# Mixer: reordering of the first convolution tap around the decay exponentials on ScalarE, and of the output-accumulation evacuations on VectorE

A Trainium2 kernel in raw Bass, reviewed for correctness before it was run.

## The reference

~~~python
import numpy as np
import jax
import jax.numpy as jnp
def _softmax(x, axis=-1):
    return jax.nn.softmax(x, axis=axis)
def _gelu(x):
    return jax.nn.gelu(x, approximate=True)
def _silu(x):
    return jax.nn.silu(x)
def _sigmoid(x):
    return jax.nn.sigmoid(x)
def _layernorm(x, axis=-1, eps=1e-05):
    m = jnp.mean(x, axis=axis, keepdims=True)
    v = jnp.var(x, axis=axis, keepdims=True)
    return (x - m) / jnp.sqrt(v + eps)
def _scatter_add(tgt, idx, src, axis=0):
    return tgt.at[idx].add(src)
def _segment_sum(src, seg, n):
    return jax.ops.segment_sum(src, seg, n)
kernel_name = 'mk_hybrid_d1_jaxref_r8_484a71'
def setup_inputs(seed: int=0):
    np.random.seed(seed)
    _w = jnp.asarray
    def _L0_attn_a_setup():
        import jax, jax.numpy as jnp
        import numpy as np
        N_HEAD = 32
        ROPE_BASE = 10000.0
        def _rope_cos_sin(T, n_elem, dtype):
            theta = 1.0 / ROPE_BASE ** (jnp.arange(0, n_elem, 2, dtype=dtype) / n_elem)
            seq_idx = jnp.arange(T, dtype=dtype)
            idx_theta = jnp.outer(seq_idx, theta)
            idx_theta2 = jnp.concatenate([idx_theta, idx_theta], axis=-1)
            return (jnp.cos(idx_theta2), jnp.sin(idx_theta2))
        def _apply_rope(x, cos, sin):
            d2 = x.shape[-1] // 2
            rot = jnp.concatenate([-x[..., d2:], x[..., :d2]], axis=-1)
            return x * cos + rot * sin
        key = jax.random.key(seed)
        k1, k2, k3, k4 = jax.random.split(key, 4)
        B, T, C = (1, 256, 512)
        s_in = 1.0 / np.sqrt(C)
        return {'x': jax.random.normal(k1, (B, T, C), jnp.float32), 'w_attn': jax.random.normal(k2, (3 * C, C), jnp.float32) * s_in, 'w_proj': jax.random.normal(k3, (C, C), jnp.float32) * s_in, 'adapter_wte': jax.random.normal(k4, (10, C), jnp.float32), 'gating': jnp.ones((1,), jnp.float32)}
    _L0_attn_a_in = _L0_attn_a_setup()
    def _L0_attn_b_setup():
        import jax, jax.numpy as jnp
        import numpy as np
        B_, L_, HID = (1, 256, 512)
        H, P, N, G, K, CS = (128, 64, 128, 8, 4, 32)
        INTER = H * P
        CONV = INTER + 2 * G * N
        PROJ = INTER + CONV + H
        GS = INTER // G
        EPS = 1e-05
        def _ssd(x, A, Bm, Cm, Dp, dt, dt_bias):
            b, l = x.shape[:2]
            nc = l // CS
            dt = jax.nn.softplus(dt + dt_bias)
            dt = jnp.clip(dt, 0.0, None)
            dA = dt * A
            rep = H // G
            Bh = jnp.repeat(Bm, rep, axis=2)
            Ch = jnp.repeat(Cm, rep, axis=2)
            xc = x.reshape(b, nc, CS, H, P)
            Bc = Bh.reshape(b, nc, CS, H, N)
            Cc = Ch.reshape(b, nc, CS, H, N)
            dtc = dt.reshape(b, nc, CS, H)
            cum = jnp.cumsum(dA.reshape(b, nc, CS, H), axis=2)
            Ldec = jnp.exp(cum[:, :, :, None, :] - cum[:, :, None, :, :])
            mask = jnp.tril(jnp.ones((CS, CS), bool))
            Ldec = jnp.where(mask[None, None, :, :, None], Ldec, 0.0)
            scores = jnp.einsum('bcihn,bcjhn->bcijh', Cc, Bc) * Ldec * dtc[:, :, None, :, :]
            y_intra = jnp.einsum('bcijh,bcjhp->bcihp', scores, xc)
            dlast = jnp.exp(cum[:, :, -1:, :] - cum)
            states = jnp.einsum('bcjh,bcjhn,bcjhp->bchpn', dtc * dlast, Bc, xc)
            cdec = jnp.exp(cum[:, :, -1, :])
            def step(s, inp):
                st, dc = inp
                return (dc[:, :, None, None] * s + st, s)
            s0 = jnp.zeros((b, H, P, N), x.dtype)
            _, prev = jax.lax.scan(step, s0, (jnp.moveaxis(states, 1, 0), jnp.moveaxis(cdec, 1, 0)))
            prev = jnp.moveaxis(prev, 0, 1)
            y_inter = jnp.einsum('bcihn,bchpn->bcihp', Cc * jnp.exp(cum)[..., None], prev)
            y = (y_intra + y_inter).reshape(b, l, H, P) + Dp[None, None, :, None] * x
            return y
        key = jax.random.key(seed)
        ks = jax.random.split(key, 5)
        s = 0.02
        return {'input_states': jax.random.normal(ks[0], (B_, L_, HID), jnp.float32), 'in_proj_w': jax.random.normal(ks[1], (PROJ, HID), jnp.float32) * s, 'conv_w': jax.random.normal(ks[2], (CONV, 1, K), jnp.float32) * 0.2, 'conv_b': jnp.zeros((CONV,), jnp.float32), 'dt_bias': jnp.ones((H,), jnp.float32), 'A_log': jnp.log(jnp.arange(1, H + 1, dtype=jnp.float32)), 'D': jnp.ones((H,), jnp.float32), 'norm_w': jnp.ones((INTER,), jnp.float32), 'out_w': jax.random.normal(ks[3], (HID, INTER), jnp.float32) * s}
    _L0_attn_b_in = _L0_attn_b_setup()
    def _L0_ffn_setup():
        import jax, jax.numpy as jnp
        import numpy as np
        IN_F = 512
        OUT_F = 512
        N_CLUSTERS = 64
        THRESHOLD = 0.01
        TEMPERATURE = 0.1
        BATCH, SEQ = (4, 256)
        key = jax.random.key(seed)
        k1, k2, k3, k4, k5 = jax.random.split(key, 5)
        s = 1.0 / np.sqrt(IN_F)
        return {'input': jax.random.normal(k1, (BATCH, SEQ, IN_F), dtype=jnp.float32), 'weight': jax.random.normal(k2, (OUT_F, IN_F), dtype=jnp.float32) * s, 'bias': jax.random.uniform(k3, (OUT_F,), dtype=jnp.float32, minval=-s, maxval=s), 'centroids': jax.random.normal(k4, (N_CLUSTERS, IN_F), dtype=jnp.float32) * s, 'assignments': jax.random.randint(k5, (OUT_F,), 0, N_CLUSTERS, dtype=jnp.int32)}
    _L0_ffn_in = _L0_ffn_setup()
    _d = {'L0_attn_a_x': _L0_attn_a_in['x'], 'L0_attn_a_w_attn': _L0_attn_a_in['w_attn'], 'L0_attn_a_w_proj': _L0_attn_a_in['w_proj'], 'L0_attn_a_adapter_wte': _L0_attn_a_in['adapter_wte'], 'L0_attn_a_gating': _L0_attn_a_in['gating'], 'L0_attn_b_in_proj_w': _L0_attn_b_in['in_proj_w'], 'L0_attn_b_conv_w': _L0_attn_b_in['conv_w'], 'L0_attn_b_conv_b': _L0_attn_b_in['conv_b'], 'L0_attn_b_dt_bias': _L0_attn_b_in['dt_bias'], 'L0_attn_b_A_log': _L0_attn_b_in['A_log'], 'L0_attn_b_D': _L0_attn_b_in['D'], 'L0_attn_b_norm_w': _L0_attn_b_in['norm_w'], 'L0_attn_b_out_w': _L0_attn_b_in['out_w'], 'L0_ffn_weight': _L0_ffn_in['weight'], 'L0_ffn_bias': _L0_ffn_in['bias'], 'L0_ffn_centroids': _L0_ffn_in['centroids'], 'L0_ffn_assignments': _L0_ffn_in['assignments']}
    _x0 = _d['L0_attn_a_x']
    _d['L0_attn_a_x'] = jax.random.normal(jax.random.fold_in(jax.random.key(seed), 1), (4, 256, 512), dtype=_x0.dtype)
    del _x0
    return _d
def reference(L0_attn_a_x, L0_attn_a_w_attn, L0_attn_a_w_proj, L0_attn_a_adapter_wte, L0_attn_a_gating, L0_attn_b_in_proj_w, L0_attn_b_conv_w, L0_attn_b_conv_b, L0_attn_b_dt_bias, L0_attn_b_A_log, L0_attn_b_D, L0_attn_b_norm_w, L0_attn_b_out_w, L0_ffn_weight, L0_ffn_bias, L0_ffn_centroids, L0_ffn_assignments):
    def _L0_attn_a_ref(x, w_attn, w_proj, adapter_wte, gating):
        import jax, jax.numpy as jnp
        import numpy as np
        N_HEAD = 32
        ROPE_BASE = 10000.0
        def _rope_cos_sin(T, n_elem, dtype):
            theta = 1.0 / ROPE_BASE ** (jnp.arange(0, n_elem, 2, dtype=dtype) / n_elem)
            seq_idx = jnp.arange(T, dtype=dtype)
            idx_theta = jnp.outer(seq_idx, theta)
            idx_theta2 = jnp.concatenate([idx_theta, idx_theta], axis=-1)
            return (jnp.cos(idx_theta2), jnp.sin(idx_theta2))
        def _apply_rope(x, cos, sin):
            d2 = x.shape[-1] // 2
            rot = jnp.concatenate([-x[..., d2:], x[..., :d2]], axis=-1)
            return x * cos + rot * sin
        B, T, C = x.shape
        H = N_HEAD
        hd = C // H
        qkv = jnp.einsum('btc,oc->bto', x, w_attn)
        q, k, v = jnp.split(qkv, 3, axis=-1)
        q = q.reshape(B, T, H, hd).transpose(0, 2, 1, 3)
        k = k.reshape(B, T, H, hd).transpose(0, 2, 1, 3)
        v = v.reshape(B, T, H, hd).transpose(0, 2, 1, 3)
        cos, sin = _rope_cos_sin(T, hd, x.dtype)
        q = _apply_rope(q, cos, sin)
        k = _apply_rope(k, cos, sin)
        scores = jnp.einsum('bhqd,bhkd->bhqk', q, k) / jnp.sqrt(jnp.asarray(hd, x.dtype))
        causal = jnp.tril(jnp.ones((T, T), bool))
        scores = jnp.where(causal, scores, jnp.asarray(-jnp.inf, x.dtype))
        attn = jax.nn.softmax(scores, axis=-1)
        y = jnp.einsum('bhqk,bhkd->bhqd', attn, v)
        aT = adapter_wte.shape[0]
        prefix = adapter_wte[None]
        aqkv = jnp.einsum('btc,oc->bto', prefix, w_attn)
        _, ak, av = jnp.split(aqkv, 3, axis=-1)
        ak = ak.reshape(1, aT, H, hd).transpose(0, 2, 1, 3)
        av = av.reshape(1, aT, H, hd).transpose(0, 2, 1, 3)
        ascores = jnp.einsum('bhqd,xhkd->bhqk', q, ak) / jnp.sqrt(jnp.asarray(C, x.dtype))
        ascores = gating[0] * jax.nn.softmax(ascores.astype(jnp.float32), axis=-1).astype(q.dtype)
        y = y + jnp.einsum('bhqk,xhkd->bhqd', ascores, av)
        y = y.transpose(0, 2, 1, 3).reshape(B, T, C)
        return jnp.einsum('btc,oc->bto', y, w_proj)
    def _L0_attn_b_ref(input_states, in_proj_w, conv_w, conv_b, dt_bias, A_log, D, norm_w, out_w):
        import jax, jax.numpy as jnp
        import numpy as np
        B_, L_, HID = (1, 256, 512)
        H, P, N, G, K, CS = (128, 64, 128, 8, 4, 32)
        INTER = H * P
        CONV = INTER + 2 * G * N
        PROJ = INTER + CONV + H
        GS = INTER // G
        EPS = 1e-05
        def _ssd(x, A, Bm, Cm, Dp, dt, dt_bias):
            b, l = x.shape[:2]
            nc = l // CS
            dt = jax.nn.softplus(dt + dt_bias)
            dt = jnp.clip(dt, 0.0, None)
            dA = dt * A
            rep = H // G
            Bh = jnp.repeat(Bm, rep, axis=2)
            Ch = jnp.repeat(Cm, rep, axis=2)
            xc = x.reshape(b, nc, CS, H, P)
            Bc = Bh.reshape(b, nc, CS, H, N)
            Cc = Ch.reshape(b, nc, CS, H, N)
            dtc = dt.reshape(b, nc, CS, H)
            cum = jnp.cumsum(dA.reshape(b, nc, CS, H), axis=2)
            Ldec = jnp.exp(cum[:, :, :, None, :] - cum[:, :, None, :, :])
            mask = jnp.tril(jnp.ones((CS, CS), bool))
            Ldec = jnp.where(mask[None, None, :, :, None], Ldec, 0.0)
            scores = jnp.einsum('bcihn,bcjhn->bcijh', Cc, Bc) * Ldec * dtc[:, :, None, :, :]
            y_intra = jnp.einsum('bcijh,bcjhp->bcihp', scores, xc)
            dlast = jnp.exp(cum[:, :, -1:, :] - cum)
            states = jnp.einsum('bcjh,bcjhn,bcjhp->bchpn', dtc * dlast, Bc, xc)
            cdec = jnp.exp(cum[:, :, -1, :])
            def step(s, inp):
                st, dc = inp
                return (dc[:, :, None, None] * s + st, s)
            s0 = jnp.zeros((b, H, P, N), x.dtype)
            _, prev = jax.lax.scan(step, s0, (jnp.moveaxis(states, 1, 0), jnp.moveaxis(cdec, 1, 0)))
            prev = jnp.moveaxis(prev, 0, 1)
            y_inter = jnp.einsum('bcihn,bchpn->bcihp', Cc * jnp.exp(cum)[..., None], prev)
            y = (y_intra + y_inter).reshape(b, l, H, P) + Dp[None, None, :, None] * x
            return y
        b, l, _ = input_states.shape
        proj = input_states @ in_proj_w.T
        gate = proj[..., :INTER]
        xBC = proj[..., INTER:INTER + CONV]
        dt = proj[..., INTER + CONV:]
        xin = jnp.moveaxis(xBC, 1, 2)
        conv = jax.lax.conv_general_dilated(xin, conv_w, (1,), [(K - 1, 0)], dimension_numbers=('NCH', 'OIH', 'NCH'), feature_group_count=CONV)
        xBC = jax.nn.silu(jnp.moveaxis(conv, 1, 2) + conv_b)
        hs = xBC[..., :INTER].reshape(b, l, H, P)
        Bm = xBC[..., INTER:INTER + G * N].reshape(b, l, G, N)
        Cm = xBC[..., INTER + G * N:].reshape(b, l, G, N)
        A = -jnp.exp(A_log)
        y = _ssd(hs, A, Bm, Cm, D, dt, dt_bias).reshape(b, l, INTER)
        g = y * jax.nn.silu(gate)
        gg = g.reshape(b, l, G, GS)
        var = jnp.mean(gg * gg, axis=-1, keepdims=True)
        g = (gg * jax.lax.rsqrt(var + EPS)).reshape(b, l, INTER) * norm_w
        return g @ out_w.T
    def _L0_ffn_ref(input, weight, bias, centroids, assignments):
        import jax, jax.numpy as jnp
        import numpy as np
        IN_F = 512
        OUT_F = 512
        N_CLUSTERS = 64
        THRESHOLD = 0.01
        TEMPERATURE = 0.1
        BATCH, SEQ = (4, 256)
        shape = input.shape
        x = input.reshape(-1, shape[-1])
        dots = jax.nn.softmax(x @ centroids.T / TEMPERATURE, axis=-1)
        hits = dots > THRESHOLD
        query_sel = jnp.any(hits, axis=1)
        cluster_sel = jnp.any(hits, axis=0)
        row_sel = cluster_sel[assignments]
        dense = x @ weight.T + bias
        out = jnp.where(query_sel[:, None] & row_sel[None, :], dense, jnp.zeros((), dense.dtype))
        return out.reshape(*shape[:-1], -1)
    x = L0_attn_a_x
    x = x + _L0_attn_a_ref(_layernorm(x, axis=-1), L0_attn_a_w_attn, L0_attn_a_w_proj, L0_attn_a_adapter_wte, L0_attn_a_gating)
    x = x + _L0_ffn_ref(_layernorm(x, axis=-1), L0_ffn_weight, L0_ffn_bias, L0_ffn_centroids, L0_ffn_assignments)
    x = x + _L0_attn_b_ref(_layernorm(x, axis=-1), L0_attn_b_in_proj_w, L0_attn_b_conv_w, L0_attn_b_conv_b, L0_attn_b_dt_bias, L0_attn_b_A_log, L0_attn_b_D, L0_attn_b_norm_w, L0_attn_b_out_w)
    x = x + _L0_ffn_ref(_layernorm(x, axis=-1), L0_ffn_weight, L0_ffn_bias, L0_ffn_centroids, L0_ffn_assignments)
    return x
_drawn_inputs = setup_inputs
def setup_inputs(seed=0):
    import zlib
    import numpy as np
    out = dict(_drawn_inputs(seed))
    spreads = {'L0_attn_b_conv_b': (0.0, 0.1),
     'L0_attn_b_dt_bias': (1.0, 0.6),
     'L0_attn_b_D': (1.0, 0.2),
     'L0_attn_b_norm_w': (1.0, 0.2)}
    factors = {'L0_attn_b_A_log': 8.0}
    for name, (base, spread) in spreads.items():
        noise = np.random.default_rng([zlib.crc32(name.encode()), seed]).standard_normal(out[name].shape)
        drawn = base * np.exp(spread * noise) if base else spread * noise
        out[name] = jnp.asarray(drawn.astype(out[name].dtype))
    for name, factor in factors.items():
        out[name] = (out[name] * factor).astype(out[name].dtype)
    return out
~~~

## The kernel before

This version passed the check below.

Parts that the change does not touch are left out, as marked.

~~~python
from contextlib import ExitStack
import numpy as np
import concourse.bass as bass
from concourse import mybir
F32 = mybir.dt.float32
F32R = mybir.dt.float32r
BF16 = mybir.dt.bfloat16
I32 = mybir.dt.int32
ALU = mybir.AluOpType
ACT = mybir.ActivationFunctionType
AX = mybir.AxisListType
P = 128
B, T, C = 4, 256, 512
ROWS = B * T
NT = ROWS // P
KT = C // P
EPS = 1e-5
MASKED = -1e30
HEADS, HD = 32, 16
SLOT = 32
HG = HEADS // 4
NPRE = 10
PG = 4
NCL = 64
THRESHOLD = 0.01
TEMPERATURE = 0.1
MH, MP, MN, MG, MK = 128, 64, 128, 8, 4
PAIRS = MH // 2 // MG
NXT = MH * MP // P
GHEADS = MH // MG
BLK = 3 * P
GS = MH * MP // MG
def at_least(engine, semaphore, value):
    if isinstance(value, int) and value <= 0:
        return
    engine.wait_ge(semaphore, value)
# ... lines 37 to 47 left out
def build_layernorm(nc, sh, ctx, tag, bank0, full, into=None):
# ... lines 49 to 51 left out
    ln.stats = ctx.enter_context(nc.sbuf_tensor(tag + "_stats", [P, NT, 6], F32))
    ln.mv = ctx.enter_context(nc.sbuf_tensor(tag + "_mv", [P, NT, 2], F32))
    ln.xn = ctx.enter_context(nc.sbuf_tensor(tag + "_xn", [P, 2, C], F32))
    ln.hi, ln.lo = into or [ctx.enter_context(nc.sbuf_tensor(tag + name, [P, KT, n * P], F32R))
# ... lines 56 to 116 left out
def build_attention(nc, sh, ins):
    with ExitStack() as ctx:
        def sb(name, shape, dt=F32):
            return ctx.enter_context(nc.sbuf_tensor("att_" + name, shape, dt))
# ... lines 121 to 130 left out
        def isb(name, shape, dt=F32):
            return inner.enter_context(nc.sbuf_tensor("att_" + name, shape, dt))
        with inner:
            ln = build_layernorm(nc, sh, inner, "ln1", 6, False)
            NRAW = 2
# ... lines 136 to 166 left out
            def _(pool):
# ... lines 168 to 177 left out
                for n, (c, k) in enumerate(chunks):
                    if k == 0 and c < 2:
                        ln.rstd_pool(pool, c)
                    pool.wait_ge(w_hi_done, n + 1)
# ... lines 182 to 337 left out
        NI = B * HG
# ... lines 339 to 364 left out
        HALVES = 2
# ... lines 366 to 384 left out
        def _(act):
# ... lines 386 to 389 left out
            for i in range(n_steps):
# ... lines 391 to 394 left out
                for stage, t in side.get(i, []):
                    if stage == "a_scores":
                        act.wait_ge(aux_free, first_use[(stage, t)] + 1)
                        act.activation(ea[:, t % 2, :, :], ea[:, t % 2, :, :], ACT.Exp,
                                       scale=4.0 / float(np.sqrt(np.float32(C)))).then_inc(a_exp, 1)
        @block.vector
        def _(dve):
# ... lines 402 to 470 left out
        def _(pe):
# ... lines 472 to 482 left out
            for u, (b, hg, half) in enumerate(units):
                if hg == 0 and half == 0:
                    pe.wait_ge(q_out, 4 * b + 4)
                at_least(pe, maxed, u - 2)
# ... lines 487 to 496 left out
                last.then_inc(scored, 1)
                if hg == HG // 2 and half == 0 and b + 1 < B:
                    turn_batch(b + 1)
            def scores(i):
# ... lines 501 to 578 left out
def build_ffn(nc, sh, ins, tag):
    with ExitStack() as ctx:
        def sb(name, shape, dt=F32):
            return ctx.enter_context(nc.sbuf_tensor(f"{tag}_{name}", shape, dt))
# ... lines 583 to 588 left out
        c_hi, c_lo = sb("c_hi", [P, KT, P], F32R), sb("c_lo", [P, KT, P], F32R)
        bias = sb("bias", [P, C])
        assigned, assigned_f = sb("assigned", [NCL, C], I32), sb("assigned_f", [NCL, C])
        cluster_id = sb("cluster_id", [NCL, 1])
# ... lines 593 to 606 left out
        BANKS = [3, 4, 5, 0, 1]
        block = ctx.enter_context(nc.Block())
        @block.sync
        def _(sp):
# ... lines 611 to 613 left out
            sp.dma_start(assigned[:, :], ins["assignments"].partition_broadcast(NCL)).then_inc(misc, 16)
            sp.dma_start(bias[:, :], ins["ffn_bias"].partition_broadcast(P)).then_inc(misc, 16)
        @block.gpsimd
        def _(pool):
# ... lines 618 to 634 left out
        def _(act):
# ... lines 636 to 643 left out
            act.wait_ge(sm, 2)
            act.activation(prob[:, :, :], prob[:, :, :], ACT.Exp, scale=1.0 / TEMPERATURE).then_inc(ex, 1)
        @block.vector
        def _(dve):
# ... lines 648 to 686 left out
            dve.wait_ge(masked, 1)
            dve.tensor_tensor(bias_m[:, :], mask[:, :], bias[:, :], ALU.mult).then_inc(masked, 1)
            dve.wait_ge(masked, 2)
            for t in range(NT):
# ... lines 691 to 737 left out
LEAD = 5
NEXT = [(kind, k) for k in range(1, PAIRS + 1) for kind in "xg"] + [("b", 0), ("c", 0)]
CONVS = [it for it in NEXT if it[0] != "g"]
RAW = 3
WCOLS = len(CONVS) * (MK + 1) + PAIRS
AUX = ([("out", 0, i) for i in range(2)] + [("cb", b) for b in range(B)] + [("out", 0, i) for i in (2, 3)]
       + [("x", 0, h) for h in range(2)] + [("var", h) for h in range(2)]
       + [(kind, k, i) for k in range(1, PAIRS) for kind, n in (("out", 4), ("x", 2)) for i in range(n)])
AUX_FIRST = [use for use in AUX if use[0] != "var" and (use[0] != "out" or use[1] > 1)]
def stream_order():
# ... lines 748 to 750 left out
    for g in range(MG):
        for kind, k in NEXT:
            gg, kk = (g + 1, 0) if kind in "bc" or k == PAIRS else (g, k)
            if gg < MG:
                order.append(tile[kind](gg, kk))
    return order
def build_mixer(nc, sh, ins):
    with ExitStack() as ctx:
        def sb(name, shape, dt=F32):
            return ctx.enter_context(nc.sbuf_tensor("mix_" + name, shape, dt))
# ... lines 761 to 763 left out
        cum_parts = nc.dram_tensor("cum_parts", (3, MH, ROWS), BF16, kind="Internal").ap()
        xnT_hi = sb("xnT_hi", [P, KT, ROWS], F32R)
        xnT_lo = sb("xnT_lo", [P, KT, ROWS], F32R)
        consts = sb("consts", [P, MG, WCOLS])
        lead_w = sb("lead_w", [P, 3 * (MK + 1)])
        norm_w = sb("norm_w", [P, MG, PAIRS])
        sel = sb("sel", [3 * GHEADS, GHEADS, P], BF16)
        dt_rows = sb("dt_rows", [P, NT, MH])
        ncum_rows = sb("ncum_rows", [P, NT, MH])
        with ExitStack() as inner:
            def isb(name, shape, dt=F32):
                return inner.enter_context(nc.sbuf_tensor("mdt_" + name, shape, dt))
# ... lines 776 to 787 left out
            def _(sp):
# ... lines 789 to 791 left out
                sp.dma_start(consts[:, :, :], ins["consts"]).then_inc(c_in, 16)
                sp.dma_start(lead_w[:, :], ins["lead_w"]).then_inc(c_in, 16)
                sp.dma_start(norm_w[:, :, :], ins["norm_w"]).then_inc(c_in, 16)
                sp.wait_ge(c_in, 5 * 16)
# ... lines 796 to 824 left out
            def _(dve):
# ... lines 826 to 873 left out
                for n in range(4):
                    dve.wait_ge(turned, n + 1)
                    dst, scale = ((dt_rows, 1.0), (ncum_rows, -1.0))[n // 2]
                    dve.tensor_scalar(dst[:, 4 * (n % 2):4 * (n % 2) + 4, :],
                                      ps[:, 2 + n, :].rearrange("p (t h) -> p t h", h=MH), scale, None, ALU.mult)
            @block.tensor
            def _(pe):
# ... lines 881 to 888 left out
                STEPS = 22
# ... lines 890 to 907 left out
        decay = sb("decay", [P, 2, B, BLK])
        xT = sb("xT", [P, 2, ROWS])
        x_dt = sb("x_dt", [P, NT, P])
        gated = sb("gated", [P, 2, ROWS])
# ... lines 912 to 921 left out
        ones_made, cur_ready = sem("ones_made"), sem("cur_ready")
        projected, tapped, convolved = sem("projected"), sem("tapped"), sem("convolved")
        silu_x, silu_g = sem("silu_conv"), sem("silu_gate")
        spread, exped, selected, mixed, y_done = (sem("spread"), sem("exped"), sem("selected"), sem("mixed"),
                                                  sem("y_done"))
        aux, aux_free, u_read = sem("aux"), sem("aux_free"), sem("u_read")
        y_skip, y_gated, g_hi_done, g_lo_done = sem("y_skip"), sem("y_gated"), sem("g_hi_done"), sem("g_lo_done")
        squared, summed = sem("squared"), sem("squares_summed")
        rstd_done = sem("rstd_done")
        block = ctx.enter_context(nc.Block())
        def n_product(g, item):
            return LEAD + len(NEXT) * g + NEXT.index(item)
        def n_conv(g, item):
# ... lines 935 to 939 left out
        LEAD_AUX = 2
        def n_aux(g, use):
            if isinstance(g, int) and g == 0:
                return LEAD_AUX + AUX_FIRST.index(use)
            return LEAD_AUX + len(AUX_FIRST) - len(AUX) + len(AUX) * g + AUX.index(use)
        TAIL = n_aux(MG, AUX[0]) - 2
# ... lines 946 to 967 left out
            def load_wo(g, k):
                at_least(sp, wo_lo_done, PAIRS * g + k - 1)
                sp.dma_start(wo_raw[:, k % 2, :], wo_stream[bass.ds(PAIRS * g + k, 1), :, :])\
                    .then_inc(wo_arrived[k % 2], 16)
            def body(g, first, last):
                at_least(sp, spread, GHEADS * g)
                for part in range(3):
                    sp.dma_start(cum[part * GHEADS:(part + 1) * GHEADS, :],
                                 cum_parts[part, bass.ds(GHEADS * g, GHEADS), :]).then_inc(cum_arrived, 16)
                w = ahead(last)
                for k in range(PAIRS):
                    for dg, j in w[2 * k:2 * k + 2]:
                        load_w(LEAD + len(NEXT) * (g + dg) + j, LEAD + j)
                    load_wo(g, k)
                for dg, j in w[2 * PAIRS:]:
                    load_w(LEAD + len(NEXT) * (g + dg) + j, LEAD + j)
            for n in range(1, LEAD + 2):
                load_w(n, n)
            over_groups(sp, body)
        @block.gpsimd
        def _(pool):
            def split_w(n, at, uses):
                if not (isinstance(n, int) and n < 3):
                    pool.wait_ge(projected, 2 * (n - 2))
                pool.wait_ge(w_arrived[at % RAW], 16 * uses)
                raw = w_raw[:, at % RAW, :].rearrange("p (k c) -> p k c", c=P)
                one = ones1[:, 0:1].unsqueeze(2).broadcast_to([P, KT, P])
                pool.tensor_tensor(w_hi[:, at % 2, :, :], raw, one, ALU.mult).then_inc(w_hi_done, 1)
                pool.wait_ge(w_hi_done, n)
                pool.tensor_tensor(w_lo[:, at % 2, :, :], raw, w_hi[:, at % 2, :, :].bitcast(F32),
                                   ALU.subtract).then_inc(w_lo_done, 1)
            def raw_uses(at):
                return at // RAW + (1 if at % RAW else 0)
            def split_ahead(g, dg, j):
                split_w(LEAD + len(NEXT) * (g + dg) + j, LEAD + j, len(NEXT) // RAW * (g + dg) + raw_uses(LEAD + j))
            def wo_low(g, k):
                pool.wait_ge(wo_hi_done, PAIRS * g + k + 1)
                pool.tensor_tensor(wo_lo[:, k % 4, :], wo_raw[:, k % 2, :], wo_hi[:, k % 4, :].bitcast(F32),
                                   ALU.subtract).then_inc(wo_lo_done, 1)
            def gate_pair(g, k):
                pair = PAIRS * g + k
                for half in range(2):
                    cols = slice(half * 512, (half + 1) * 512)
                    pool.wait_ge(silu_g, 2 * pair + half + 1)
                    pool.wait_ge(y_skip, 2 * pair + half + 1)
                    pool.tensor_tensor(gated[:, k % 2, cols], xT[:, k % 2, cols], gated[:, k % 2, cols], ALU.mult)\
                        .then_inc(y_gated, 1)
                for half in range(2):
                    cols = slice(half * 512, (half + 1) * 512)
                    pool.wait_ge(g_hi_done, 2 * pair + half + 1)
                    pool.tensor_tensor(g_lo[:, k % 4, cols], gated[:, k % 2, cols],
                                       g_hi[:, k % 4, cols].bitcast(F32), ALU.subtract).then_inc(g_lo_done, 1)
                if k:
                    pool.wait_ge(squared, pair + 1)
                    pool.tensor_tensor(squares[:, :], squares[:, :], square[:, :], ALU.add).then_inc(summed, 1)
            def group_rstd(g, at):
                pool.wait_ge(aux_free, at)
                pool.tensor_tensor(rstd[:, :], rstd[:, :], sh.mhalf[:, 0:1].broadcast_to([P, NT]), ALU.pow)\
                    .then_inc(rstd_done, 1)
            def body(g, first, last):
                w = ahead(last)
                for k in range(PAIRS):
                    if k == 1 and not first:
                        group_rstd(g - 1, n_aux(g, ("var", 1)) + 1)
                    for n, (dg, j) in enumerate(w[2 * k:2 * k + 2]):
                        split_ahead(g, dg, j)
                        if n == 0:
                            wo_low(g, k)
                    if not w[2 * k:2 * k + 2]:
                        wo_low(g, k)
                    gate_pair(g, k)
                for dg, j in w[2 * PAIRS:]:
                    split_ahead(g, dg, j)
            pool.memset(ones1[:, :], 1.0).then_inc(ones_made, 1)
            pool.wait_ge(ones_made, 1)
            for n in range(1, LEAD + 2):
                split_w(n, n, raw_uses(n))
            over_groups(pool, body)
            group_rstd(MG - 1, TAIL + NT + 2)
        @block.scalar
        def _(act):
            def tap0(n_prod, dst, w, bias):
                for half in range(2):
                    act.wait_ge(projected, 2 * (n_prod - 1) + half + 1)
                    act.activation(dst[:, half * 512:(half + 1) * 512], ps[:, half, :], ACT.Identity,
                                   scale=w, bias=bias).then_inc(tapped, 1)
            def silu_conv(n_cv, dst):
                act.wait_ge(convolved, 6 * (n_cv + 1))
                act.activation(dst, dst, ACT.Silu).then_inc(silu_x, 1)
            def silu_gate(n_prod, dst):
                for half in range(2):
                    act.wait_ge(projected, 2 * (n_prod - 1) + half + 1)
                    act.activation(dst[:, half * 512:(half + 1) * 512], ps[:, half, :], ACT.Silu).then_inc(silu_g, 1)
            def cur_conv(item):
                c = CONVS.index(item)
                return cur[:, c * MK + MK - 1:c * MK + MK], cur[:, len(CONVS) * MK + c:len(CONVS) * MK + c + 1]
            def exps(g, k, a, first):
                head = GHEADS * g + 2 * k + a
                hc = 2 * k + a
                act.wait_ge(selected, head + 1)
                for b in range(B):
                    act.activation(decay[:, a, b, 2 * P:BLK], ps[:, 2 + b // 2, (b % 2) * T + P:(b % 2 + 1) * T],
                                   ACT.Exp, bias=cur_ncum[:, 2 * b, hc:hc + 1])
                for b in range(B):
                    for i in range(2):
                        diag = decay[:, a, b, i * P:(i + 1) * P]
                        last = act.activation(diag, diag, ACT.Exp, bias=cur_ncum[:, 2 * b + i, hc:hc + 1])
                last.then_inc(exped, 1)
            def scale_wo(g, k, first):
                n = PAIRS * g + k + 1
                if not (first and k < 4):
                    act.wait_ge(aux, slots_free(g, k))
                act.wait_ge(wo_arrived[k % 2], 16 * (PAIRS // 2 * g + k // 2 + 1))
                raw = wo_raw[:, k % 2, :]
                act.activation(raw, raw, ACT.Identity, scale=cur_norm[:, k:k + 1]).then_inc(wo_scaled, 1)
                act.wait_ge(wo_scaled, n)
                act.activation(wo_hi[:, k % 4, :], raw, ACT.Identity).then_inc(wo_hi_done, 1)
            def high(g, k, first):
                if not (first and k < 4):
                    act.wait_ge(aux, slots_free(g, k))
                for half in range(2):
                    cols = slice(half * 512, (half + 1) * 512)
                    act.wait_ge(y_gated, 2 * (PAIRS * g + k) + half + 1)
                    act.activation(g_hi[:, k % 4, cols], gated[:, k % 2, cols], ACT.Identity).then_inc(g_hi_done, 1)
            def squares_of(g, k, g_next):
                act.wait_ge(y_gated, 2 * (PAIRS * g + k + 1))
                if k:
                    at_least(act, summed, (PAIRS - 1) * g + k - 1)
                    act.activation(square[:, :], gated[:, k % 2, :], ACT.Square).then_inc(squared, 1)
                else:
                    if g_next is not None:
                        act.wait_ge(aux, n_aux(g_next, ("var", 1)) + 1)
                    act.activation(squares[:, :], gated[:, k % 2, :], ACT.Square).then_inc(squared, 1)
            def body(g, first, last):
                act.wait_ge(cur_ready, g + 1)
                for k in range(PAIRS):
                    has_next = not (last and k == PAIRS - 1)
                    buf = (k + 1) % 2
                    exps(g, k, 0, first)
                    if k:
                        squares_of(g, k - 1, None if first else g)
                    elif not first:
                        squares_of(g - 1, PAIRS - 1, None)
                    if has_next:
                        if not (first and k == 0):
                            act.wait_ge(y_gated, 2 * (PAIRS * g + k))
                        w, bias = cur_conv(("x", k + 1))
                        tap0(n_product(g, ("x", k + 1)), xT[:, buf, :], w, bias)
                    scale_wo(g, k, first)
                    exps(g, k, 1, first)
                    if has_next:
                        silu_conv(n_conv(g, ("x", k + 1)), xT[:, buf, :])
                        if not (first and k == 0):
                            act.wait_ge(squared, PAIRS * g + k)
                            act.wait_ge(g_lo_done, 2 * (PAIRS * g + k))
                        silu_gate(n_product(g, ("g", k + 1)), gated[:, buf, :])
                    high(g, k, first)
                if not last:
                    for kind, dst in (("b", bT), ("c", cT)):
                        w, bias = cur_conv((kind, 0))
                        tap0(n_product(g, (kind, 0)), dst, w, bias)
                    for kind, dst in (("b", bT), ("c", cT)):
                        silu_conv(n_conv(g, (kind, 0)), dst[:, :])
            for n, dst in ((1, bT), (2, cT), (3, xT[:, 0, :])):
                tap0(n, dst, lead_w[:, (n - 1) * MK + MK - 1:(n - 1) * MK + MK],
                     lead_w[:, 3 * MK + n - 1:3 * MK + n])
            for n, dst in ((1, bT[:, :]), (2, cT[:, :]), (3, xT[:, 0, :])):
                silu_conv(n - 1, dst)
            silu_gate(4, gated[:, 0, :])
            over_groups(act, body)
            squares_of(MG - 1, PAIRS - 1, None)
        @block.vector
        def _(dve):
            def conv_taps(n_cv, dst, w, half):
                dve.wait_ge(tapped, 2 * n_cv + half + 1)
                d = dst[:, half * 512:(half + 1) * 512].rearrange("p (b t) -> p b t", t=T)
                src = ps[:, half, :].rearrange("p (b t) -> p b t", t=T)
                for shift in range(1, MK):
                    done = 6 * n_cv + 3 * half + shift
                    if shift > 1:
                        dve.wait_ge(convolved, done - 1)
                    dve.scalar_tensor_tensor(out=d[:, :, shift:T], in0=src[:, :, 0:T - shift],
                                             scalar=w[:, MK - 1 - shift:MK - shift], in1=d[:, :, shift:T],
                                             op0=ALU.mult, op1=ALU.add).then_inc(convolved, 1)
            def scale_x(before, first_head):
                for half in range(2):
                    dve.wait_ge(aux, before + half + 1)
                    dtb = dt_rows[:, 4 * half:4 * half + 4, bass.ds(first_head, 2)]
                    dve.tensor_tensor(x_dt[:, 4 * half:4 * half + 4, :].rearrange("p t (h c) -> p t h c", c=MP),
                                      aux_bank(half).rearrange("p (t h c) -> p t h c", t=4, c=MP),
                                      dtb.unsqueeze(3).broadcast_to([P, 4, 2, MP]), ALU.mult).then_inc(aux_free, 1)
            def cur_w(item):
                c = CONVS.index(item)
                return cur[:, c * MK:(c + 1) * MK]
            def causal(g, k, a, first):
                head = GHEADS * g + 2 * k + a
                dve.wait_ge(spread, head + 1)
                at_least(dve, y_done, 2 * (PAIRS * g + k))
                for half in range(2):
                    last = dve.tensor_tensor(decay[:, a, 2 * half:2 * half + 2, 0:T].rearrange("p b (i c) -> p b i c", c=P),
                                             ps[:, 2 + half, :].rearrange("p (b i c) -> p b i c", i=2, c=P),
                                             sh.mask_kq[:, :].unsqueeze(1).unsqueeze(1).broadcast_to([P, 2, 2, P]),
                                             ALU.min)
                last.then_inc(selected, 1)
            def mix(g, k, a):
                head = GHEADS * g + 2 * k + a
                dve.wait_ge(exped, head + 1)
                dve.tensor_tensor(decay[:, a, :, :], decay[:, a, :, :], cb[:, :, :], ALU.mult).then_inc(mixed, 1)
            def take_out(before, i, t, fresh):
                dve.wait_ge(aux, before + i + 1)
                if fresh:
                    dve.tensor_copy(u[:, t, :], aux_bank(i)).then_inc(aux_free, 1)
                else:
                    dve.tensor_tensor(u[:, t, :], u[:, t, :], aux_bank(i), ALU.add).then_inc(aux_free, 1)
            def take_outs(g, k, which, first):
                if first and k < 2:
                    return
                if k in (2, 3) and 0 in which and not first:
                    dve.wait_ge(u_read, 2 * g - 3 + k)
                for i in which:
                    take_out(n_aux(g, ("out", k, i)) - i, i, 4 * (k % 2) + i, k in (2, 3))
            def variance(before):
                for half in range(2):
                    dve.wait_ge(aux, before + half + 1)
                    dve.tensor_scalar(rstd[:, 4 * half:4 * half + 4], aux_bank(half)[:, 0:4],
                                      1.0 / GS, EPS, ALU.mult, ALU.add).then_inc(aux_free, 1)
            def add_to_x(g, half, taken):
                dve.wait_ge(rstd_done, g + 1)
                dve.wait_ge(aux_free, taken)
                for t in range(4 * half, 4 * half + 4):
                    last = dve.scalar_tensor_tensor(out=x[:, t, :], in0=u[:, t, :], scalar=rstd[:, t:t + 1],
                                                    in1=x[:, t, :], op0=ALU.mult, op1=ALU.add)
                last.then_inc(u_read, 1)
            def body(g, first, last):
                if not first:
                    dve.wait_ge(exped, GHEADS * g)
                    dve.wait_ge(wo_scaled, PAIRS * g)
                    dve.wait_ge(convolved, 6 * n_conv(g, CONVS[0]))
                dve.tensor_copy(cur[:, :], consts[:, bass.ds(g, 1), :].rearrange("p a c -> p (a c)"))
                dve.tensor_copy(cur_norm[:, :], norm_w[:, bass.ds(g, 1), :].rearrange("p a k -> p (a k)"))
                dve.tensor_copy(cur_ncum[:, :, :], ncum_rows[:, :, bass.ds(GHEADS * g, GHEADS)]).then_inc(cur_ready, 1)
                dve.wait_ge(cur_ready, g + 1)
                for k in range(PAIRS):
                    has_next = not (last and k == PAIRS - 1)
                    pair = PAIRS * g + k
                    causal(g, k, 0, first)
                    if k:
                        scale_x(n_aux(g, ("x", k - 1, 0)), GHEADS * g + 2 * k)
                    if k == 1 and not first:
                        variance(n_aux(g, ("var", 0)))
                    if k == 0:
                        take_outs(g, k, (0, 1), first)
                    if has_next:
                        conv_taps(n_conv(g, ("x", k + 1)), xT[:, (k + 1) % 2, :], cur_w(("x", k + 1)), 0)
                    if k:
                        take_outs(g, k, (0, 1), first)
                    causal(g, k, 1, first)
                    if has_next:
                        conv_taps(n_conv(g, ("x", k + 1)), xT[:, (k + 1) % 2, :], cur_w(("x", k + 1)), 1)
                    if k == 0:
                        for b in range(B):
                            dve.wait_ge(aux, n_aux(g, ("cb", b)) + 1)
                            dve.tensor_copy(cb[:, b, :], aux_of(("cb", b))[:, 0:BLK]).then_inc(aux_free, 1)
                        dve.wait_ge(aux_free, n_aux(g, ("cb", B - 1)) + 1)
                    mix(g, k, 0)
                    mix(g, k, 1)
                    take_outs(g, k, (2, 3), first)
                    if not first and k in (1, 2):
                        add_to_x(g - 1, k - 1, n_aux(g, ("out", k, 3)) + 1)
                    d_col = len(CONVS) * (MK + 1) + k
                    for half in range(2):
                        dve.wait_ge(y_done, 2 * pair + half + 1)
                        cols = slice(half * 512, (half + 1) * 512)
                        dve.scalar_tensor_tensor(out=xT[:, k % 2, cols], in0=xT[:, k % 2, cols],
                                                 scalar=cur[:, d_col:d_col + 1], in1=ps[:, 4 + half, :],
                                                 op0=ALU.mult, op1=ALU.add).then_inc(y_skip, 1)
                if not last:
                    for kind, dst in (("b", bT), ("c", cT)):
                        for half in range(2):
                            conv_taps(n_conv(g, (kind, 0)), dst, cur_w((kind, 0)), half)
                        if kind == "b":
                            scale_x(n_aux(g, ("x", PAIRS - 1, 0)), GHEADS * g + GHEADS)
            for n, dst in ((1, bT), (2, cT), (3, xT[:, 0, :])):
                for half in range(2):
                    conv_taps(n - 1, dst, lead_w[:, (n - 1) * MK:n * MK], half)
            scale_x(0, 0)
            over_groups(dve, body)
            for t in range(NT):
                take_out(TAIL, t, t, False)
            variance(TAIL + NT)
            for half in range(2):
                add_to_x(MG - 1, half, TAIL + NT)
        @block.tensor
        def _(pe):
            before = [(None, 0)]
            def product(n, at):
                pe.wait_ge(w_lo_done, n)
                for half in range(2):
                    kind, count = before[0]
                    if kind == "conv":
                        pe.wait_ge(convolved, 6 * count + 3 * half + 3)
                    elif kind == "gate":
                        pe.wait_ge(silu_g, 2 * count + half + 1)
                    cols = slice(half * 512, (half + 1) * 512)
                    three_pass(pe, ps[:, half, :], lambda k: (w_hi[:, at % 2, k, :], w_lo[:, at % 2, k, :]),
                               lambda k: (xnT_hi[:, k, cols], xnT_lo[:, k, cols])).then_inc(projected, 1)
            def next_product(g, item):
                product(n_product(g, item), LEAD + NEXT.index(item))
                before[0] = ("gate", n_gate(g, item[1])) if item[0] == "g" else ("conv", n_conv(g, item))
            def spread_cum(g, k, a, first):
                head = GHEADS * g + 2 * k + a
                if k == 0 and a == 0:
                    pe.wait_ge(cum_arrived, 3 * 16 * (g + 1))
                at_least(pe, exped, head)
                for half in range(2):
                    last = pe.matmul(ps[:, 2 + half, :], sel[:, 2 * k + a, :],
                                     cum[:, half * 512:(half + 1) * 512], start=True, stop=True)
                last.then_inc(spread, 1)
            def turn_x(uses, conv, buf):
                pe.wait_ge(silu_x, conv + 1)
                for half in range(2):
                    at_least(pe, aux_free, uses + half - 1)
                    for j in range(4):
                        t = 4 * half + j
                        last = pe.transpose(aux_bank(half)[:, j * P:(j + 1) * P], xT[:, buf, t * P:(t + 1) * P],
                                            sh.ident[:, :])
                    last.then_inc(aux, 1)
            def out_rows(uses, pairs, s0, t, wait):
                if wait:
                    pe.wait_ge(g_lo_done, 2 * pairs - 1 + t // 4)
                    pe.wait_ge(wo_lo_done, pairs)
                pe.wait_ge(aux_free, uses - 1)
                cols = slice(t * P, (t + 1) * P)
                three_pass(pe, aux_bank(t), lambda s: (g_hi[:, s0 + s, cols], g_lo[:, s0 + s, cols]),
                           lambda s: (wo_hi[:, s0 + s, :], wo_lo[:, s0 + s, :]), 2).then_inc(aux, 1)
            def out_with(g, k, which, first):
                if first and k < 2:
                    return
                k0 = k - k % 2
                for i in which:
                    out_rows(n_aux(g, ("out", k, i)), PAIRS * g + k0, (k0 - 2) % 4, 4 * (k % 2) + i, i == 0)
            def sum_squares(g, uses):
                pe.wait_ge(summed, (PAIRS - 1) * (g + 1))
                for half in range(2):
                    pe.wait_ge(aux_free, uses + half - 1)
                    for j in range(4):
# ... lines 1314 to 1346 left out
            def body(g, first, last):
                if not first:
                    before[0] = ("conv", n_conv(g - 1, CONVS[-1]))
                for k in range(PAIRS):
                    has_next = not (last and k == PAIRS - 1)
                    spread_cum(g, k, 0, first)
                    if k == 0:
                        out_with(g, k, (0, 1), first)
                    if k == 1 and not first:
                        sum_squares(g - 1, n_aux(g, ("var", 0)))
                    if has_next:
                        next_product(g, ("x", k + 1))
                    if k:
                        out_with(g, k, (0, 1), first)
                    spread_cum(g, k, 1, first)
                    if k == 0:
                        b_dot_c(g)
                    if has_next:
                        next_product(g, ("g", k + 1))
                    out_with(g, k, (2, 3), first)
                    y_of_pair(g, k, first)
                    if has_next and k < PAIRS - 1:
                        turn_x(n_aux(g, ("x", k, 0)), n_conv(g, ("x", k + 1)), (k + 1) % 2)
                if not last:
                    next_product(g, ("b", 0))
                    turn_x(n_aux(g, ("x", PAIRS - 1, 0)), n_conv(g, ("x", PAIRS)), 0)
# ... lines 1373 to 1381 left out
def build(nc, ins, out):
    with ExitStack() as ctx:
# ... lines 1384 to 1386 left out
        def sem(name):
            sh.held.append(nc.alloc_semaphore(name=name))
            return sh.held[-1]
        sh.sem = sem
        sb = lambda name, shape, dt=F32: ctx.enter_context(nc.sbuf_tensor(name, shape, dt))
        sh.ps = ctx.enter_context(nc.psum_tensor("ps", [P, 8, 512], F32))
# ... lines 1393 to 1418 left out
def mixer_arrays(a):
    tiles = a["L0_attn_b_in_proj_w"].reshape(-1, P, KT, P).transpose(0, 3, 2, 1)
    taps = a["L0_attn_b_conv_w"].reshape(-1, P, MK)
    bias = a["L0_attn_b_conv_b"].reshape(-1, P)
    order = stream_order()
    convs = [t - NXT for t in order[1:] if NXT <= t < 2 * NXT + 2 * MG]
    lead, convs = convs[:3], convs[3:]
    columns = lambda tiles_: np.concatenate([taps[t] for t in tiles_] + [bias[t][:, None] for t in tiles_], axis=1)
    skip = np.repeat(a["L0_attn_b_D"].reshape(MG, PAIRS, 2), MP, axis=2)
    consts = np.zeros((MG, P, WCOLS), np.float32)
    for g in range(MG):
        mine = convs[len(CONVS) * g:len(CONVS) * (g + 1)]
        mine = mine + [mine[-1]] * (len(CONVS) - len(mine))
        consts[g, :, :len(CONVS) * (MK + 1)] = columns(mine)
        consts[g, :, len(CONVS) * (MK + 1):] = skip[g].T
    return {
        "w_in_stream": tiles[order].reshape(len(order), P, KT * P),
        "w_out_T": a["L0_attn_b_out_w"].T.reshape(NXT, P, C),
        "lead_w": columns(lead),
        "consts": consts.transpose(1, 0, 2),
        "norm_w": a["L0_attn_b_norm_w"].reshape(MG, PAIRS, P).transpose(2, 0, 1),
# ... lines 1440 to 1442 left out
def kernel(**inputs):
# ... lines 1444 to 1462 left out
    for name, v in arrays.items():
        v = np.ascontiguousarray(v)
        given["in_" + name] = v
        ins[name] = nc.dram_tensor("in_" + name, v.shape, mybir.dt.from_np(v.dtype), kind="ExternalInput").ap()
    out = nc.dram_tensor("out_rows", (ROWS, C), F32, kind="ExternalOutput").ap()
# ... lines 1468 to 1471 left out
~~~

## The change

The change aims to start the convolution of the next pair earlier. `tap0` now handles one half at a time: half 0 runs before `exps(g, k, 0, first)` and half 1 right after it, ahead of `squares_of`, so VectorE can begin `conv_taps` while ScalarE works on the exponentials. On VectorE, `take_outs(g, k, (0, 1), first)` is split for k > 0, so that `causal(g, k, 1, first)` and the second half's taps no longer wait behind the second output tile.

~~~diff
--- before.py
+++ after.py
@@ -1045,13 +1045,12 @@
             over_groups(pool, body)
             group_rstd(MG - 1, TAIL + NT + 2)
         @block.scalar
         def _(act):
-            def tap0(n_prod, dst, w, bias):
-                for half in range(2):
-                    act.wait_ge(projected, 2 * (n_prod - 1) + half + 1)
-                    act.activation(dst[:, half * 512:(half + 1) * 512], ps[:, half, :], ACT.Identity,
-                                   scale=w, bias=bias).then_inc(tapped, 1)
+            def tap0(n_prod, dst, w, bias, half):
+                act.wait_ge(projected, 2 * (n_prod - 1) + half + 1)
+                act.activation(dst[:, half * 512:(half + 1) * 512], ps[:, half, :], ACT.Identity,
+                               scale=w, bias=bias).then_inc(tapped, 1)
             def silu_conv(n_cv, dst):
                 act.wait_ge(convolved, 6 * (n_cv + 1))
                 act.activation(dst, dst, ACT.Silu).then_inc(silu_x, 1)
             def silu_gate(n_prod, dst):
@@ -1102,18 +1101,20 @@
                 act.wait_ge(cur_ready, g + 1)
                 for k in range(PAIRS):
                     has_next = not (last and k == PAIRS - 1)
                     buf = (k + 1) % 2
+                    if has_next:
+                        if not (first and k == 0):
+                            act.wait_ge(y_gated, 2 * (PAIRS * g + k))
+                        w, bias = cur_conv(("x", k + 1))
+                        tap0(n_product(g, ("x", k + 1)), xT[:, buf, :], w, bias, 0)
                     exps(g, k, 0, first)
+                    if has_next:
+                        tap0(n_product(g, ("x", k + 1)), xT[:, buf, :], w, bias, 1)
                     if k:
                         squares_of(g, k - 1, None if first else g)
                     elif not first:
                         squares_of(g - 1, PAIRS - 1, None)
-                    if has_next:
-                        if not (first and k == 0):
-                            act.wait_ge(y_gated, 2 * (PAIRS * g + k))
-                        w, bias = cur_conv(("x", k + 1))
-                        tap0(n_product(g, ("x", k + 1)), xT[:, buf, :], w, bias)
                     scale_wo(g, k, first)
                     exps(g, k, 1, first)
                     if has_next:
                         silu_conv(n_conv(g, ("x", k + 1)), xT[:, buf, :])
@@ -1124,14 +1125,16 @@
                     high(g, k, first)
                 if not last:
                     for kind, dst in (("b", bT), ("c", cT)):
                         w, bias = cur_conv((kind, 0))
-                        tap0(n_product(g, (kind, 0)), dst, w, bias)
+                        for half in range(2):
+                            tap0(n_product(g, (kind, 0)), dst, w, bias, half)
                     for kind, dst in (("b", bT), ("c", cT)):
                         silu_conv(n_conv(g, (kind, 0)), dst[:, :])
             for n, dst in ((1, bT), (2, cT), (3, xT[:, 0, :])):
-                tap0(n, dst, lead_w[:, (n - 1) * MK + MK - 1:(n - 1) * MK + MK],
-                     lead_w[:, 3 * MK + n - 1:3 * MK + n])
+                for half in range(2):
+                    tap0(n, dst, lead_w[:, (n - 1) * MK + MK - 1:(n - 1) * MK + MK],
+                         lead_w[:, 3 * MK + n - 1:3 * MK + n], half)
             for n, dst in ((1, bT[:, :]), (2, cT[:, :]), (3, xT[:, 0, :])):
                 silu_conv(n - 1, dst)
             silu_gate(4, gated[:, 0, :])
             over_groups(act, body)
@@ -1219,17 +1222,19 @@
                         take_outs(g, k, (0, 1), first)
                     if has_next:
                         conv_taps(n_conv(g, ("x", k + 1)), xT[:, (k + 1) % 2, :], cur_w(("x", k + 1)), 0)
                     if k:
-                        take_outs(g, k, (0, 1), first)
+                        take_outs(g, k, (0,), first)
                     causal(g, k, 1, first)
                     if has_next:
                         conv_taps(n_conv(g, ("x", k + 1)), xT[:, (k + 1) % 2, :], cur_w(("x", k + 1)), 1)
                     if k == 0:
                         for b in range(B):
                             dve.wait_ge(aux, n_aux(g, ("cb", b)) + 1)
                             dve.tensor_copy(cb[:, b, :], aux_of(("cb", b))[:, 0:BLK]).then_inc(aux_free, 1)
                         dve.wait_ge(aux_free, n_aux(g, ("cb", B - 1)) + 1)
+                    if k:
+                        take_outs(g, k, (1,), first)
                     mix(g, k, 0)
                     mix(g, k, 1)
                     take_outs(g, k, (2, 3), first)
                     if not first and k in (1, 2):
~~~

## The check

The check is the build for the chip, then a run in the instruction-level simulator with its race detector on. The run must end, and the outputs must be finite and agree with the reference within bounds. The ways it can end:

A. it passes
B. a data race: two accesses to the same memory (SBUF, PSUM or DRAM) that nothing orders, a PSUM bank conflict among them
C. a semaphore race: a wait that different increments can meet, or an increment or clear that is not ordered with a wait and can change what the wait sees
D. deadlock or hang: instructions wait on each other for ever, whether the build finds the cycle, the simulator stops, or the run times out
E. NaN or inf turns up in an output or on the way
F. wrong values: finite, but they differ from the reference by more than the check allows
G. a read of memory that was never written or still holds another tile's data, or an access out of bounds
H. the build refuses the kernel: no space, an operand or instruction that the hardware rules do not allow, or a check of the builder such as low-precision accumulation
I. the chip stops the program with an error

## The review, before the run

**In-order streams and cross-engine waits (highest risk).** Each engine runs its own stream in order. Moving both `tap0` halves ahead of `squares_of` therefore makes every later ScalarE signal depend on the product x(k+1). The question is whether that product depends on `squared`.

- PE: `product` begins with `pe.wait_ge(w_lo_done, n)`, so the split weights must come from GpSimd first.
- GpSimd, trip k: it splits `w[2*k:2*k+2]`, with `wo_low` after the first split, then runs `gate_pair(g, k)`. For k > 0 that ends with `pool.wait_ge(squared, pair + 1)`. The remaining `w[2 * PAIRS:]` is split only after the k loop.

The body of `ahead` is not shown, but its contents follow from counts. LEAD = 5 and `NEXT` has 18 items. The prologue splits n = 1..6, and `pool.wait_ge(w_hi_done, n)` forces ascending order. The loop of body(0) therefore splits n = 7..22, and the tail splits n = 23 and 24. `n_product(1, ("x", 1))` = 5 + 18 = 23.

Inside a group this is safe. Pool trip k splits x(k+2) and g(k+2) before `gate_pair(g, k)` waits for `squared`. ScalarE trip k+1 needs only x(k+2) before it runs `squares_of(g, k)`.

At the group boundary, g = 1, k = 0:

- ScalarE passes `y_gated >= 16`. `tap0` half 0 then waits for `projected >= 2*22 + 1 = 45`, the first half of product 23.
- PE cannot run product 23 before `w_lo_done >= 23`.
- GpSimd is in `gate_pair(0, 7)`. It has issued both `y_gated` and both `g_lo_done` increments and waits for `squared >= 8`. Split 23 comes after this wait.
- `squared` stands at 7, from pairs 0 to 6. The eighth increment is `squares_of(g - 1, PAIRS - 1, None)` in ScalarE's body(1), now placed after both `tap0` halves.

This is a closed cycle: ScalarE waits for PE, PE for GpSimd, GpSimd for ScalarE. Nothing else increments `squared`. Before the change, `squares_of(0, 7)` preceded `tap0` and, with its `y_gated` and `summed` waits met by what GpSimd had already issued, needed only `exps(1, 0, 0)`, which depends on `spread_cum` and `causal` and not on product 23. The old order therefore had no cycle. This is the place that deserves the least trust.

**Earlier `y_gated` wait.** It needs the previous pair's `y_skip`, `y_done` and `silu_g`. All are produced without `exps(g, k, 0)`, so this wait alone is safe.

**`tapped` counts.** Half 0 still precedes half 1, with two increments per convolution. VectorE's `2 * n_cv + half + 1` still matches, and the prologue and b/c calls keep the same sequence.

**xT reuse.** The same `y_gated` wait guards the write to `xT[:, buf]`. Half 1 follows it in program order.

**PSUM banks 0 and 1.** ScalarE reads `ps[:, half, :]` after `projected`, VectorE after `tapped`. PE rewrites a half only after `convolved` or `silu_g`. These guards are unchanged.

**Banks 2 and 3.** `spread_cum(g, k, 1)` waits for `exped`, and `exps` waits for `selected`. Putting half 0 first only delays them.

**Aux banks after the `take_outs` split.** PE waits for `aux_free >= uses - 1`. Output 2 thus needs output 0 taken, and output 3 needs output 1 taken. VectorE frees both before `mix` and before `take_outs (2, 3)`. Between them PE waits directly on VectorE only for the two conv halves, which VectorE does not hold behind output 2. There is no cycle here, and the order of `aux_free` increments is unchanged.

**`u` hazards.** The `u_read` wait fires for `(0,)` because 0 is in `which`. The later `(1,)` call follows it on the same engine.

**`var` at k = 1.** `squares_of(g, 0, g)` waits for `aux` of the variance sums. PE issues these before product x2, so the move creates no cycle there.

**Shapes, dtypes, numerics.** No operand, slice or arithmetic changes. Group 0 runs all eight trips without blocking, so the stall comes at the start of group 1.

Chances: A 4%, B 2%, C 1%, D 91%, E 0.5%, F 0.5%, G 0.5%, H 0.3%, I 0.2%.

Forecast: D

## The result

The version deadlocked.

~~~text
DeadlockException: Deadlock detected!
simulate(): machine quiescent with 8 timeline(s) still parked — deadlock:
  core 0 I-12631: parked on SemWait { wait: SyncWait { sync_type: semaphore, id: 124, ant_name: Some("mix_w_lo_done"), wait_mode: sem_ge_reg, wait_value: None, wait_reg: Some("SP_tmp_4345") }, receive_overhead_ns: 0 }
  core 0 I-12682: parked on DeviceAcquire { device: Engine { engine: Activation, component: WAIT_STAGE }, role: OTHER, parts: DeviceParts { mask: 65535, mode: 0 } }
  core 0 I-12770: parked on SemWait { wait: SyncWait { sync_type: semaphore, id: 124, ant_name: Some("mix_w_lo_done"), wait_mode: sem_ge_reg, wait_value: None, wait_reg: Some("PE_tmp_9784") }, receive_overhead_ns: 12 }
  core 0 I-4826: parked on SemWait { wait: SyncWait { sync_type: semaphore, id: 148, ant_name: Some("mix_squared"), wait_mode: sem_ge_imm, wait_value: Some(8), wait_reg: None }, receive_overhead_ns: 35 }
  core 0 I-4828: parked on DeviceAcquire { device: Engine { engine: Pool, component: WAIT_STAGE }, role: OTHER, parts: DeviceParts { mask: 65535, mode: 0 } }
  core 0 I-5867: parked on SemWait { wait: SyncWait { sync_type: semaphore, id: 131, ant_name: Some("mix_projected"), wait_mode: sem_ge_reg, wait_value: None, wait_reg: Some("Activation_tmp_5864") }, receive_overhead_ns: 8 }
  core 0 I-7474: parked on SemWait { wait: SyncWait { sync_type: semaphore, id: 132, ant_name: Some("mix_tapped"), wait_mode: sem_ge_reg, wait_value: None, wait_reg: Some("DVE_tmp_7471") }, receive_overhead_ns: 7 }
  core 0 I-7476: parked on DeviceAcquire { device: Engine { engine: DVE, component: WAIT_STAGE }, role: OTHER, parts: DeviceParts { mask: 65535, mode: 0 } }
  Core 0: PE waits for PL, PL waits for ACT, ACT waits for PE.
  The program has branches, so an instruction said to be still to come may never run.
  Core 0: PE is stuck at I-12770 (FusedRegOps, just before kernel.py:92): mix_w_lo_done (Sem124) is 22 and must be >= 23. PL I-4831 (TensorTensor, kernel.py:997) would add 1, but comes 3 instructions after I-4826, where PL is stuck; 31 more instructions would add to it.
  Core 0: PL is stuck at I-4826 (TensorTensor, kernel.py:1022): mix_squared (Sem148) is 7 and must be >= 8. ACT I-5903 (Activation, kernel.py:1095) would add 1, but comes 19 instructions after I-5867, where ACT is stuck; 16 more instructions would add to it.
  Core 0: ACT is stuck at I-5867 (Activation, kernel.py:1051): mix_projected (Sem131) is 44 and must be >= 45. PE I-9809 (Matmult, kernel.py:94) would add 1, but comes 12 instructions after I-12770, where PE is stuck; 63 more instructions would add to it.
[cut]
~~~

## The repair

A later version passed the same check. Against the failing version:

~~~diff
--- before.py
+++ after.py
@@ -1011,44 +1011,50 @@
                     pool.wait_ge(silu_g, 2 * pair + half + 1)
                     pool.wait_ge(y_skip, 2 * pair + half + 1)
                     pool.tensor_tensor(gated[:, k % 2, cols], xT[:, k % 2, cols], gated[:, k % 2, cols], ALU.mult)\
                         .then_inc(y_gated, 1)
                 for half in range(2):
                     cols = slice(half * 512, (half + 1) * 512)
                     pool.wait_ge(g_hi_done, 2 * pair + half + 1)
                     pool.tensor_tensor(g_lo[:, k % 4, cols], gated[:, k % 2, cols],
                                        g_hi[:, k % 4, cols].bitcast(F32), ALU.subtract).then_inc(g_lo_done, 1)
+            def add_square(g, k):
                 if k:
-                    pool.wait_ge(squared, pair + 1)
+                    pool.wait_ge(squared, PAIRS * g + k + 1)
                     pool.tensor_tensor(squares[:, :], squares[:, :], square[:, :], ALU.add).then_inc(summed, 1)
             def group_rstd(g, at):
                 pool.wait_ge(aux_free, at)
                 pool.tensor_tensor(rstd[:, :], rstd[:, :], sh.mhalf[:, 0:1].broadcast_to([P, NT]), ALU.pow)\
                     .then_inc(rstd_done, 1)
             def body(g, first, last):
                 w = ahead(last)
                 for k in range(PAIRS):
+                    mine = w[2 * k:2 * k + 2]
+                    for dg, j in mine[:1]:
+                        split_ahead(g, dg, j)
+                    if k:
+                        add_square(g, k - 1)
+                    elif not first:
+                        add_square(g - 1, PAIRS - 1)
                     if k == 1 and not first:
                         group_rstd(g - 1, n_aux(g, ("var", 1)) + 1)
-                    for n, (dg, j) in enumerate(w[2 * k:2 * k + 2]):
+                    wo_low(g, k)
+                    for dg, j in mine[1:]:
                         split_ahead(g, dg, j)
-                        if n == 0:
-                            wo_low(g, k)
-                    if not w[2 * k:2 * k + 2]:
-                        wo_low(g, k)
                     gate_pair(g, k)
                 for dg, j in w[2 * PAIRS:]:
                     split_ahead(g, dg, j)
             pool.memset(ones1[:, :], 1.0).then_inc(ones_made, 1)
             pool.wait_ge(ones_made, 1)
             for n in range(1, LEAD + 2):
                 split_w(n, n, raw_uses(n))
             over_groups(pool, body)
+            add_square(MG - 1, PAIRS - 1)
             group_rstd(MG - 1, TAIL + NT + 2)
         @block.scalar
         def _(act):
             def tap0(n_prod, dst, w, bias, half):
                 act.wait_ge(projected, 2 * (n_prod - 1) + half + 1)
                 act.activation(dst[:, half * 512:(half + 1) * 512], ps[:, half, :], ACT.Identity,
                                scale=w, bias=bias).then_inc(tapped, 1)
             def silu_conv(n_cv, dst):
                 act.wait_ge(convolved, 6 * (n_cv + 1))
~~~

## Which parts matter

Each of these was run through the same check:

- only the part of the repair at lines 1020 to 1021 (from `if k:`) of the failing version: deadlocked, as before
- the repair without its part at lines 1030 to 1037 (from `if k == 1 and not first:`) of the failing version: deadlocked, as before
- the repair without its part at lines 1046 to 1046 (from `group_rstd(MG - 1, TAIL + NT + 2)`) of the failing version: deadlocked, as before

## Why

The fault lies in the new ScalarE order. In each trip with `has_next`, `tap0(n_product(g, ("x", k + 1)), xT[:, buf, :], w, bias, 0)` now stands ahead of `exps(g, k, 0, first)` and of `squares_of`. Before the change, `squares_of` came before `tap0`. At a group boundary this closes a ring of three engines.

**The numbers.** `PAIRS` is 8, `LEAD` is 5 and `NEXT` has 18 items, so `n_product(1, ("x", 1))` = 5 + 18 + 0 = 23. `tap0` half 0 waits for `projected` >= 2 * 22 + 1 = 45, the value in the message. GpSimd's wait for `squared` >= 8 is `pair + 1` with pair 7, that is g = 0, k = 7.

**Code order on each engine.**
- ScalarE, g = 1, k = 0: `tap0` half 0, `exps`, `tap0` half 1, then `squares_of(g - 1, PAIRS - 1, None)`, which makes the eighth `squared` increment.
- GpSimd, g = 0: the `squared` wait at the end of `gate_pair(0, 7)`, then the loop over `w[2 * PAIRS:]`. Six splits run in the prologue and sixteen in the k loop. Split 23 is therefore the first of that tail.
- PE: `pe.wait_ge(w_lo_done, n)` with n = 23, then the matmuls that increment `projected`.

**The ring.** ScalarE waits for PE's product 23. PE waits for GpSimd's split 23. GpSimd waits for ScalarE's square of pair 7. The message shows 44 against 45, 22 against 23 and 7 against 8. In each case the missing increment is later in the stream of an engine that is already stuck. `ahead` is left out above, but the count of 22 confirms where the tail begins.

VectorE, parked on `mix_tapped`, and the `mix_w_lo_done` wait held in an SP register are not named in the ring. The `take_outs` split and the per-half `tap0` counts stay in the passing version and neither is part of the ring, so they are not the fault.

**The repair.** It leaves ScalarE alone and takes the `squared` wait out of `gate_pair`, into `add_square`. The body calls `add_square(g, k - 1)`, or `add_square(g - 1, PAIRS - 1)` at k = 0, one trip later. GpSimd now leaves group 0 and runs splits 23 and 24 without waiting for pair 7's square. Product 23 can run, `tap0` passes, `squares_of` follows, and the delayed add finds its value. The dependency itself is gone, so this is a cure.

**The partial runs.** All three deadlocked. The last two show that the parts at lines 1030 to 1037 and at line 1046 are needed; no run leaves out lines 1020 to 1021 alone, but they define `add_square`, which the other two parts call. The messages are not printed; the code gives a reason for each run.
- With only lines 1020 to 1021, nothing calls `add_square` and `summed` never rises. `squares_of(0, 2)` waits for `summed` >= 1.
- Without lines 1030 to 1037, the only call comes after `over_groups`, too late for that same wait.
- Without line 1046, the last add is missing. `summed` ends at 55, while `sum_squares(MG - 1, ...)` would wait for 7 * 8 = 56; its call is in lines left out.

**Not settled.** Lines 1030 to 1037 also place `group_rstd` after the first split and `wo_low` after the add. No run separates these moves from the `add_square` calls; by the code, breaking the ring does not need them. Keeping `squares_of` before `tap0` at k = 0 would also break the ring by the same reading, not run.

## On a chip

It would hang on a chip too, because three in-order engine streams wait on semaphore values that only instructions behind those waits can produce. This rests on the code and on the Trainium skill's "Debugging Trainium Hangs" page, which lists an unsatisfiable set of semaphore waits as a cause of hangs that end in an execution timeout. No chip run is shown.

## The review in hindsight

The review was right in both letter and cause. The deciding step was to number the weight splits through the group boundary: "The loop of body(0) therefore splits n = 7..22, and the tail splits n = 23 and 24." Setting that against `n_product(1, ("x", 1))` = 23 placed split 23 behind GpSimd's last `squared` wait.

It then asked what ScalarE still owed at that point and found the eighth `squared` increment behind `tap0`. Its values of 45, 23 and 8, with `squared` at 7, are those in the tool message.

It also separated the trips inside a group, where the split of x(k+2) precedes the wait, from the boundary, where it does not. A check of one middle trip would have found no cycle. Its clearing of the `take_outs` split and the `tapped` counts is borne out: the passing version keeps both, and neither is part of the ring.

## What to carry to other kernels

When a wait moves earlier in one engine's stream, list the signals that now come after it and trace who needs them before the awaited value can be made. Do this with real numbers at group boundaries, where work handled in a tail after the loop sits behind the loop's last wait. When the cure is to delay a consumer by one trip, move its calls, the boundary call and the final call together: here each incomplete form of the repair that was run still deadlocked. Check too that the delayed consumer's input is still guarded against being overwritten; here `squares_of` waits for `summed` before it rewrites `square`.
